# A change to a kernel

A Trainium2 kernel in raw Bass. Each change is traced through the code before it is run; then its result is given, and at the end why.

## The inputs

The reference program's inputs, by name, type and shape:

~~~text
L0_attn_x: float32 [16, 512, 128]
L0_attn_Wq: float32 [128, 128]
L0_attn_Wk: float32 [128, 32]
L0_attn_Wv: float32 [128, 32]
L0_attn_Wo: float32 [128, 128]
L0_ffn_Win: float32 [128, 64]
L0_ffn_bin_: float32 [64]
L0_ffn_W1: float32 [64, 16]
L0_ffn_b1: float32 [64, 16]
L0_ffn_W2: float32 [64, 16]
L0_ffn_b2: float32 [64]
L0_ffn_Wout: float32 [64, 128]
L0_ffn_bout: float32 [128]
L1_attn_W_toP: float32 [128, 64]
L1_attn_W_U: float32 [128, 64, 4]
L1_attn_W_F: float32 [128, 64]
L1_attn_W_V: float32 [64, 4]
L1_attn_W_lam: float32 [64, 64]
L1_attn_B_mat: float32 [64, 64]
L1_attn_C_mat: float32 [64, 64]
L1_attn_W_fromP: float32 [64, 128]
L1_ffn_gate_w: float32 [8, 128]
L1_ffn_w1: float32 [8, 128, 512]
L1_ffn_w2: float32 [8, 512, 128]
~~~

## The kernel

This version passes the check below. Parts that the changes do not touch are left out, as marked.

~~~python
from contextlib import ExitStack
import concourse.bass as bass
from concourse import mybir
F32 = mybir.dt.float32
BF16 = mybir.dt.bfloat16
U32 = mybir.dt.uint32
F32R = mybir.dt.float32r
ALU = mybir.AluOpType
ACT = mybir.ActivationFunctionType
AX = mybir.AxisListType
P = 128
NB = 16
T = 512
D = 128
C = T // P
EPS = 1e-5
NH, NKV = 16, 4
HD = D // NH
GH = NH // NKV
SCALE = HD ** -0.5
PARTS = 3
KEPT = [PARTS - j for j in range(PARTS)]
KFIRST = [sum(KEPT[:j]) for j in range(PARTS)]
KQ = sum(KEPT) * HD
KM = KQ + 2
HALF = P // 2
MASKED = -1.0e38
M = 64
# ... lines 29 to 31 left out
E = 8
F = 512
FC = F // P
K = 2 * T // E
PR = 64
W = 2
TURNS = NB // W
# ... lines 39 to 42 left out
class Constants:
    def __init__(self, nc, w, sb, sem):
        self.nc, self.w, self.h = nc, w, {}
        h = self.h
        for n, s, d in [
            ("nb1p", [P, HT], F32), ("w2d", [P, HT, M], F32), ("woutz", [P, W, D], F32), ("gbias", [P, len(HV)], F32),
            ("yrow", [P, D], F32), ("cosk", [W * NKV * HD, T], F32), ("sink", [W * NKV * HD, T], F32),
            ("selb", [P, 2 * P], BF16), ("maskb", [P, P], BF16),
            ("wtf", [P, P], F32), ("wlam", [P, PR], F32), ("bmat", [PR, PR], F32), ("wcw", [P, D], F32),
            ("b1w2", [P, HT], F32), ("csum", [P, len(HV)], F32), ("wv4", [P, M * 4], F32), ("ct", [PR, PR], F32),
        ]:
            h[n] = sb(n, s, d)
        packs = []
        for name, columns in (("pack", PACK), ("pack_late", PACK_LATE)):
            pack, first = sb(name, [P, sum(c for _, c in columns)], F32), 0
            for n, c in columns:
                h[n] = pack[:, first:first + c]
                first += c
            packs.append((pack[:], w[name]))
        self.of_ffn = [packs[0], (h["yrow"][:], w["bout"].to_broadcast([P, D]))]
        self.of_rope = [packs[1], (h["cosk"][:], w["cosk"]), (h["sink"][:], w["sink"])]
        self.of_scan = [(h["wv4"][:], w["wv4"].to_broadcast([P, M * 4])), (h["wtf"][:, M:P], w["wf"]), (h["wlam"][PR:P, :], w["wlam"]),
                        (h["bmat"][:], w["bmat"]), (h["ct"][:], w["ct"]), (h["wcw"][0:PR, :], w["wfromp"])]
        self.ffn_in, self.rope_in, self.scan_in = sem("ffn_in"), sem("rope_in"), sem("scan_in")
        self.zeroed, self.folded, self.summed, self.biased = sem("zeroed"), sem("folded"), sem("summed"), sem("biased")
        self.gbias_full, self.prepared = sem("gbias_full"), sem("prepared")
        self.wu_done, self.wt_done, self.wc_full, self.scan_done = sem("wu_done"), sem("wt_done"), sem("wc_full"), sem("scan_done")
    def load(self, sp, xres, x_in):
        def load_x(i):
            sp.dma_start(xres[:, i * W:(i + 1) * W, :].rearrange("p n (c d) -> p n c d", c=C),
                         self.w["x"][i * W:(i + 1) * W].rearrange("n (c p) d -> p n c d", p=P)).then_inc(x_in[i], 16)
        load_x(0)
        for dst, src in self.of_ffn:
            sp.dma_start(dst, src).then_inc(self.ffn_in, 16)
# ... lines 77 to 83 left out
    def arrived(self, eng):
        eng.wait_ge(self.ffn_in, 16 * len(self.of_ffn))
    def prepare(self, dve, bank):
        v, h = self.nc.vector, self.h
        b1w2, csum = h["b1w2"], h["csum"]
        self.arrived(dve)
# ... lines 90 to 92 left out
        for x, made in enumerate(HV.values()):
            part = v.tensor_reduce(csum[:, x:x + 1], b1w2[:, 0:made], AX.X, ALU.add)
# ... lines 95 to 101 left out
        for b in range(W):
            half = slice(b * M, (b + 1) * M)
            v.tensor_copy(h["woutz"][half, b, :], h["wout2"][half, :])
        v.tensor_scalar(h["yrow"][:], h["yrow"][:], 0.5, None, ALU.mult)
        dve.wait_ge(self.gbias_full, 1)
        v.tensor_scalar(h["gbias"][:], bank[:, 0:len(HV)], 0.5, None, ALU.mult).then_inc(self.prepared, 1)
        dve.wait_ge(self.prepared, 1)
    def fold_bias(self, pe, bank):
        pe.wait_ge(self.biased, 1)
        pe.matmul(bank[:, 0:len(HV)], self.h["pairsum"][:], self.h["csum"][:], start=True, stop=True).then_inc(self.gbias_full, 1)
    def prepare_scan(self, dve, bank):
        v, h = self.nc.vector, self.h
        v.tensor_copy(h["selb"][:], h["self"][:])
        v.tensor_copy(h["maskb"][:], h["maskf"][:])
        dve.wait_ge(self.scan_in, 16 * len(self.of_scan))
        v.tensor_tensor(h["wu"][:], h["wu"][:], h["wv4"][:], ALU.mult).then_inc(self.wu_done, 1)
        dve.wait_ge(self.wu_done, 1)
        v.tensor_reduce(h["wtf"][:, 0:M], h["wu"][:].rearrange("p (m a) -> p m a", a=4), AX.X, ALU.add).then_inc(self.wt_done, 1)
        dve.wait_ge(self.wt_done, 1)
        v.tensor_tensor(h["wtf"][:, 0:M], h["wtf"][:, 0:M], h["wtop"][:], ALU.add)
        dve.wait_ge(self.wc_full, 1)
        v.tensor_copy(h["wcw"][PR:P, :], bank[PR:P, 0:D]).then_inc(self.scan_done, 1)
        dve.wait_ge(self.scan_done, 1)
    def fold_out(self, pe, bank):
        pe.wait_ge(self.scan_in, 16 * len(self.of_scan))
        pe.matmul(bank[PR:P, 0:D], self.h["ct"][:], self.h["wcw"][0:PR, :], start=True, stop=True).then_inc(self.wc_full, 1)
class Norm:
    def __init__(self, nc, name, sb, sem, h, xres):
        self.nc, self.h, self.xres = nc, h, xres
        self.stats = sb(name + "_stats", [P, W * C, 6], F32)
        self.mv = sb(name + "_mv", [P, W * C, 2], F32)
        self.vare = sb(name + "_vare", [P, W * C], F32)
        self.less = sb(name + "_less", [P, W * C], F32)
        self.rstd = sb(name + "_rstd", [P, W * C], F32)
        self.shift = sb(name + "_shift", [P, W * C], F32)
        self.xhat = [sb(f"{name}_xhat{b}", [P, T], F32) for b in range(W)]
        self.stats_done, self.mv_done = sem(name + "_stats_done"), sem(name + "_mv_done")
        self.var_done, self.rstd_done, self.shift_done = sem(name + "_var_done"), sem(name + "_rstd_done"), sem(name + "_shift_done")
        self.xhat_done = sem(name + "_xhat_done")
        self.dve_turn, self.pool_turn = sem(name + "_dve_turn"), sem(name + "_pool_turn")
# ... lines 142 to 192 left out
class Gate:
    def __init__(self, nc, sb, sem, h, probs, bank):
        self.nc, self.h, self.probs, self.bank = nc, h, probs, bank
        self.each = probs[:].rearrange("p c (n e) -> p (c n) e", e=E)
        self.mx = sb("mx", [P, C * NB], F32)
        self.den = sb("den", [P, C * NB], F32)
        self.rden = sb("rden", [P, C * NB], F32)
        self.scored, self.read, self.maxed, self.lessened = sem("scored"), sem("scores_read"), sem("maxed"), sem("lessened")
        self.exp_done, self.summed, self.inverted = sem("exp_done"), sem("summed"), sem("inverted")
        self.probs_done = sem("probs_done")
    def tensor(self, pe, i, b, xhat_t):
        if b == 0:
            after(pe, self.read, i)
        for c in range(C):
            at = (b * C + c) * E
            mm = pe.matmul(self.bank[:, at:at + E], xhat_t[:, c * P:(c + 1) * P], self.h["gw"][:], start=True, stop=True)
        mm.then_inc(self.scored, 1)
    def keep(self, dve, i):
        dve.wait_ge(self.scored, (i + 1) * W)
        self.nc.vector.tensor_copy(self.probs[:, :, bass.ds(i * W * E, W * E)].rearrange("p c (b e) -> p b c e", b=W),
                                   self.bank[:, 0:W * C * E].rearrange("p (b c e) -> p b c e", b=W, c=C)).then_inc(self.read, 1)
# ... lines 214 to 216 left out
    def softmax(self, dve):
        v = self.nc.vector
        dve.wait_ge(self.read, TURNS)
        v.tensor_reduce(self.mx[:], self.each, AX.X, ALU.max).then_inc(self.maxed, 1)
# ... lines 221 to 223 left out
        v.tensor_reduce(self.den[:], self.each, AX.X, ALU.add).then_inc(self.summed, 1)
# ... lines 225 to 233 left out
def after(eng, sem, value):
    if not (isinstance(value, int) and value <= 0):
        eng.wait_ge(sem, value)
# ... lines 237 to 244 left out
        turn(r + 4, r + 3, r + 2, r + 1)
    turn(None, TURNS - 1, TURNS - 2, TURNS - 3)
    turn(None, None, TURNS - 1, TURNS - 2)
    turn(None, None, None, TURNS - 1)
def unrolled(turn):
# ... lines 250 to 256 stand in the diff
    gbias = h["gbias"][:, at:at + 1]
    with ExitStack() as tmp:
        t = lambda n, s, d: tmp.enter_context(nc.sbuf_tensor(f"{name}_{n}", s, d))
        s = lambda n: sem(f"{name}_{n}")
        bank = lambda n: tmp.enter_context(nc.psum_tensor(f"{name}_{n}_ps", [P, T], F32))
        if qkv:
            norm1 = Norm(nc, "n1", t, s, h, xres)
        norm2 = Norm(nc, "n2", t, s, h, xres)
        xhat_t = [t(f"xhat_t{b}", [P, T], F32) for b in range(W)]
        xhat2_t = [t(f"xhat2_t{b}", [P, T], F32) for b in range(W)]
# ... lines 267 to 273 stand in the diff
        xt2_ps = s_ps if qkv else y_ps
        x_loaded = s("x_loaded")
        xt_full, xt_read, s_full, s_read, hid_done, hid_a_done, hid_used = (
            s("xt_full"), s("xt_read"), s("s_full"), s("s_read"), s("hid_done"), s("hid_a_done"), s("hid_used"))
        g_read, bias_added, y_full, x_added, xt2_full, xt2_read = (
            s("g_read"), s("bias_added"), s("y_full"), s("x_added"), s("xt2_full"), s("xt2_read"))
        bias_turn = s("bias_turn")
        if qkv:
            KR = NKV * HD
            TILES = [(f"q{b}", P) for b in range(W)] + [("k", W * KR)]
            NT = len(TILES)
            OUT = [16] * W + [16 * W * PARTS]
            rot = {}
            for n, rows in TILES:
                rot[n] = dict(a=t(f"{n}a", [rows, T], F32), b=t(f"{n}b", [rows, T], F32),
                              parts=t(f"{n}parts", [rows, PARTS, T], BF16))
# ... lines 290 to 298 left out
        with nc.Block() as block:
            @block.sync
            def _(sp):
                if qkv:
                    constants.load(sp, xres, x_in)
                    for i in range(TURNS):
                        sp.wait_ge(x_in[i], 16)
                        sp.sem_inc(x_loaded, 1)
                def parts(i):
# ... lines 308 to 312 left out
                    for b in range(W):
                        rows = loads.k_dram[i * W + b].rearrange("(x p) t -> p x t", p=KR)
# ... lines 315 to 323 left out
                if qkv:
                    due = [(u, g) for u in range(2) for g in range(NKV)]
                    for i in range(TURNS):
                        parts(i)
                        if i == 1:
                            for u in range(2):
                                sp.wait_ge(loads.keys_set, u + 1)
# ... lines 331 to 345 left out
            def _(pe):
                def channels(i):
                    for j in range(HT):
                        for b in range(W):
# ... lines 350 to 353 left out
                            mm = pe.matmul(g_ps[b * M:(b + 1) * M, :], h["w2d"][:, j, :], hid[b][j][:],
                                           start=(j == 0), stop=(j == HT - 1))
                            if b == W - 1:
                                mm.then_inc(hid_used, 1)
                def output(i, tail):
                    pe.wait_ge(g_read, i + 1)
                    for b in range(W):
                        if qkv and tail is not None:
                            after(pe, rope_read, tail * 2 * NT)
                        for c in range(C):
                            mm = pe.matmul(y_ps[b][:, c * P:(c + 1) * P], g_t[:, c * P:(c + 1) * P], h["woutz"][:, b, :],
                                           start=True, stop=True)
                        mm.then_inc(y_full, 1)
# ... lines 367 to 374 left out
                def keys(i):
                    for j, wt in enumerate(("wk", "wks")):
                        pe.wait_ge(rope_read, i * 2 * NT + j + 1)
                        for b in range(W):
                            mm = pe.matmul(r_ps[j][b * KR:(b + 1) * KR, :], h[wt][:], xhat2_t[b][:], start=True, stop=True)
                        mm.then_inc(rope_full, 1)
                def values(i):
                    pe.wait_ge(rope_read, i * 2 * NT + 3)
                    for b in range(W):
                        for c in range(C):
                            mm = pe.matmul(r_ps[2][:, (b * C + c) * KR:(b * C + c + 1) * KR], xhat2_t[b][:, c * P:(c + 1) * P], h["wv"][:],
                                           start=True, stop=True)
                    mm.then_inc(v_full, 1)
# ... lines 388 to 391 left out
                def turn_first(head):
                    for b in range(W):
                        pe.wait_ge(norm1.xhat_done, head * W + b + 1)
                        transpose_chunks(pe, xt_ps[b], norm1.xhat[b], h["ident"]).then_inc(xt_full, 1)
                def project_in(head):
                    for b in range(W):
                        pe.wait_ge(xt_read, head * W + b + 1)
                        pe.matmul(s_ps[b][:], h["win2"][:], xhat_t[b][:], start=True, stop=True).then_inc(s_full, 1)
# ... lines 400 to 403 left out
                def turn_qkv(ahead, head, middle, tail):
                    if is_first(middle):
                        pe.wait_ge(constants.prepared, 1)
# ... lines 407 to 425 left out
                def turn_gate(ahead, head, middle, tail):
# ... lines 427 to 440 left out
                if qkv:
                    constants.arrived(pe)
                    constants.fold_bias(pe, r_ps[1])
                pipeline(pe, turn_qkv if qkv else turn_gate)
# ... lines 445 to 450 stand in the diff
            def _(act):
                a = nc.scalar
                def split(tail, steps):
                    for x in steps:
# ... lines 455 to 462 left out
                def turn(ahead, head, middle, tail):
                    if qkv and is_first(middle):
                        act.wait_ge(constants.prepared, 1)
# ... lines 466 to 472 left out
                    if head is not None:
                        for b in range(W):
                            act.wait_ge(xt_full, head * W + b + 1)
                            a.activation(xhat_t[b][:], xt_ps[b][:], ACT.Copy).then_inc(xt_read, 1)
                    if qkv and tail is not None and not is_first(tail):
                        split(tail - 1, LATE)
                    if head is not None:
                        for b in range(W):
                            act.wait_ge(s_full, head * W + b + 1)
                            a.activation(s_in[b][:], s_ps[b][:], ACT.Identity, bias=h["bin2"][:]).then_inc(s_read, 1)
                        for b in range(W):
                            act.wait_ge(s_read, head * W + b + 1)
# ... lines 485 to 511 left out
            def _(pool):
# ... lines 513 to 532 left out
                def turn(ahead, head, middle, tail):
                    if head is not None:
                        if qkv and is_first(head):
                            pool.wait_ge(constants.prepared, 1)
# ... lines 537 to 559 left out
            def _(dve):
                v = nc.vector
                def hidden(i, *parts):
                    for j in range(made):
                        for b in parts:
                            dve.wait_ge(s_read, i * W + b + 1)
# ... lines 566 to 568 left out
                def rope(i, x):
                    n, rows = TILES[x]
                    after(dve, parts_out[x], i * OUT[x])
                    for j, (dst, tab) in enumerate((("a", "cos"), ("b", "sin"))):
                        dve.wait_ge(rope_full, (i * NT + x) * 2 + j + 1)
                        v.tensor_tensor(rot[n][dst][:], r_ps[(2 * x + j) % 4][0:rows, :], h[tab + n[0]][:], ALU.mult).then_inc(rope_read, 1)
                def turn(ahead, head, middle, tail):
                    if ahead is not None and (qkv or not is_first(ahead)):
                        if qkv and isinstance(ahead, int):
                            dve.wait_ge(x_in[ahead], 16)
                        elif qkv:
                            dve.wait_ge(x_loaded, ahead + 1)
# ... lines 581 to 583 left out
                    if qkv and is_first(tail):
                        dve.wait_ge(constants.rope_in, 16 * len(constants.of_rope))
                    if middle is not None:
                        dve.wait_ge(bias_added, middle + 1)
                        for b in range(W):
                            dve.wait_ge(y_full, middle * W + b + 1)
                            v.tensor_tensor(xres[:, middle * W + b, :], y_ps[b][:], xres[:, middle * W + b, :], ALU.add).then_inc(x_added, 1)
# ... lines 591 to 599 left out
                    if qkv and tail is not None:
                        dve.wait_ge(v_full, tail + 1)
                        v.tensor_copy(v_all[:, bass.ds(tail * W, W), :],
                                      r_ps[2][:, 0:W * C * KR].rearrange("p (b x) -> p b x", b=W)).then_inc(v_read, 1)
                    if not qkv and tail is not None and not is_first(tail):
                        gate.keep(dve, tail - 1)
                    if not qkv and ahead is not None and not is_first(ahead):
                        norm1.apply_dve(dve, ahead, xt_full)
# ... lines 608 to 613 stand in the diff
class Loads:
    def __init__(self, sb, sem, q_dram, k_dram):
        self.q_dram, self.k_dram = q_dram, k_dram
        self.qr = [sb(f"qr{u}", [P, NH // 2 * T], BF16) for u in range(2)]
        self.kr = [sb(f"kr{u}", [P, NKV * T], BF16) for u in range(2)]
        self.arrived = [[sem(f"qk_in{u}{g}") for g in range(NKV)] for u in range(2)]
        self.keys_set = sem("keys_set")
    def clear(self, eng):
        for u in range(2):
            eng.memset(self.kr[u][:], 1.0).then_inc(self.keys_set, 1)
    def load(self, sp, n, u, g):
        q = self.q_dram[n].rearrange("(r g a s) t -> s g r a t", g=NKV, a=2, s=2)
        k = self.k_dram[n].rearrange("(r h) t -> r h t", h=NKV)
        for half in range(2):
            for j, kept in enumerate(KEPT):
                at = half * HALF + KFIRST[j] * HD
                sp.dma_start(self.qr[u][at:at + kept * HD, g * 2 * T:(g + 1) * 2 * T].rearrange("r (a t) -> r a t", a=2),
                             q[half, g, 0:kept * HD]).then_inc(self.arrived[u][g], 16)
            sp.dma_start(self.kr[u][half * HALF:half * HALF + KQ, g * T:(g + 1) * T], k[:, g, :]).then_inc(self.arrived[u][g], 16)
LA = 3
X_TILES = [[(0, j, 0)] for j in range(GH)] + [[(1, j, 0), (3, j, 384)] for j in range(GH)] + \
          [[(2, i, 0), (2, i + 2, 256)] for i in range(GH // 2)]
NX = len(X_TILES)
S_TILES = [(3, (0, 1)), (3, (2, 3)), (2, (0, 1)), (2, (2, 3)), (1, (0, 1, 2, 3)), (0, (0, 1, 2, 3))]
NS = len(S_TILES)
S_AFTER = {0: 0, 2: 1, 3: 2, 5: 3, 6: 4, 8: 5}
NG = NKV // 2
# ... lines 641 to 647 stand in the diff
        ps = lambda n, s, d: tmp.enter_context(nc.psum_tensor(f"at_{n}_ps", s, d))
        s = lambda n: sem(f"at_{n}")
# ... lines 650 to 669 stand in the diff
        pool_turn = s("pool_turn")
        def schedule(eng, first, step, flush):
            first()
            step(0, 0, 0)
            with eng.Fori(0, NB // 2 - 2) as i:
# ... lines 675 to 685 left out
        FIRST, LAST = (0, 0, 0), (NB - 1, 1, NB // 2 - 1)
        def use(n, g, rows):
            if is_first(n):
                return LA - 1 + g + (0 if rows else 1)
# ... lines 690 to 692 left out
        with nc.Block() as block:
            @block.sync
            def _(sp):
                def maxima(n, u, r, g):
                    sp.wait_ge(m2_done, n * NKV + g + 1)
                    sp.dma_start(m_dram[u].rearrange("a r q -> r a q")[g * GH * C:(g + 1) * GH * C], m_parts[g % 2][:]).then_inc(m_stored, 16)
                    sp.wait_ge(m_stored, (n * NKV + g + 1) * 16)
                    for half in range(2):
                        sp.dma_start(qr[u][half * HALF + KQ:half * HALF + KM, g * 2 * T:(g + 1) * 2 * T].rearrange("a (x t) -> a x t", x=2),
                                     m_dram[u].rearrange("a (g x s c) q -> s g a x (c q)", g=NKV, x=2, s=2)[half, g]).then_inc(m_in[u][g], 16)
                def first():
                    for g in range(LA - 1):
                        maxima(*FIRST, g)
                def step(n, u, r):
                    for g in range(NKV):
                        ahead = later(n, u, r, g, LA - 1)
                        if ahead is not None:
                            maxima(*ahead)
                        if not (isinstance(n, int) and n + 2 >= NB):
                            sp.wait_ge(x_full, (n * NKV + g + 1) * NX)
                            loads.load(sp, n + 2, u, g)
# ... lines 714 to 739 stand in the diff
                    after(pe, x_read, (n * NKV + g) * NX + i - 1)
                    rows = slice(i % 2 * HALF, i % 2 * HALF + KM)
                    for c, j, at in X_TILES[i]:
                        q0 = (g * 2 + j // 2) * T
                        mm = pe.matmul(x_ps[i % 2][:, at:at + T - c * P], kr[u][rows, g * T + c * P:g * T + (c + 1) * P],
                                       qr[u][rows, q0 + c * P:q0 + T], start=True, stop=True)
                    mm.then_inc(x_full, 1)
                def weigh(n, u, g, chunks):
                    if chunks[0] == 0 and g == 0:
                        pe.wait_ge(va_done, n + 1)
                    if chunks[0] == 0 and g % 2 == 0:
                        after(pe, o_copied, n * NG + g // 2)
# ... lines 752 to 754 left out
                    for c, j, i, at in order:
                        mm = pe.matmul(o_ps[32 * j:32 * j + 32, c * P:T], va[u][:, c, g, :], p_sb[g % 2][:, i, at:at + T - c * P],
                                       start=(c == 0 and g % 2 == 0), stop=(c == 3 and g % 2 == 1))
                    if chunks[-1] == 3:
                        mm.then_inc(pv_done, 1)
                def max_rows(n, u, r, g, at):
                    pe.wait_ge(s_read, (n * NKV + g + 1) * NS)
                    after(pe, misc_read, at)
                    pe.transpose(misc[0:GH * C, 0:P], negmax[u][:, g * GH:(g + 1) * GH, :].rearrange("p j c -> p (j c)"),
                                 h["ident"][:]).then_inc(misc_full, 1)
# ... lines 765 to 768 left out
                def turn_normal(at):
                    pe.wait_ge(misc_read, at)
                    for c in range(C):
                        mm = pe.transpose(misc[:, c * P:(c + 1) * P], o_n[:, c, :], h["ident"][:])
                    mm.then_inc(misc_full, 1)
                def project(at):
                    pe.wait_ge(misc_read, at)
                    for c in range(C):
                        mm = pe.matmul(misc[:, c * P:(c + 1) * P], o_nt[:, c * P:(c + 1) * P], h["wo"][:], start=True, stop=True)
                    mm.then_inc(misc_full, 1)
                def step(n, u, r):
                    for g in range(NKV):
                        ahead, ahead_rows = later(n, u, r, g, LA), later(n, u, r, g, LA - 1)
# ... lines 782 to 788 stand in the diff
                                weigh(n, u, g - 1, WEIGH[i])
                            elif i in WEIGH and not is_first(n):
                                weigh(n - 1, 1 - u, NKV - 1, WEIGH[i])
                            if i == MISC_AT and g == 3:
                                turn_output(n, 0, use(n, g, False))
                            elif i == MISC_AT and not is_first(n):
                                if g == 0:
                                    turn_output(n - 1, 1, use(n, g, False))
                                elif g == 1:
                                    turn_normal(use(n, g, False))
# ... lines 799 to 809 stand in the diff
                    for chunks in WEIGH.values():
                        weigh(n, u, NKV - 1, chunks)
                    turn_output(n, 1, done)
                    turn_normal(done + 1)
                    project(done + 2)
                first()
# ... lines 816 to 819 left out
            def _(act):
                a = nc.scalar
                def copy_rows(n, g, at):
                    act.wait_ge(misc_full, at + 1)
                    after(act, m2_done, n * NKV + g - 1)
                    a.activation(m_row[g % 2][:], misc[0:GH * C, 0:P], ACT.Copy).then_inc(misc_read, 1)
# ... lines 826 to 831 left out
                def step(n, u, r):
                    for g in range(NKV):
                        ahead_rows = later(n, u, r, g, LA - 1)
                        after(act, pv_done, n * NKV + g - 1)
                        for i in range(NX):
                            act.wait_ge(x_full, (n * NKV + g) * NX + i + 1)
                            a.activation(p_sb[g % 2][:, i, :], x_ps[i % 2][:], ACT.Exp, scale=SCALE).then_inc(x_read, 1)
# ... lines 839 to 846 left out
                def first():
# ... lines 848 to 855 left out
            def _(pool):
# ... lines 857 to 873 left out
                def step(n, u, r):
                    for g in range(NKV):
                        ahead_rows = later(n, u, r, g, LA - 1)
                        for i in range(1, NX, 2):
                            pool.wait_ge(x_read, (n * NKV + g) * NX + i + 1)
# ... lines 879 to 888 left out
                def first():
# ... lines 890 to 897 left out
                    pool.wait_ge(ones_done, 2)
                    values(0, 0, 0)
                    for g in range(LA - 1):
                        max_parts(0, g, g)
                schedule(pool, first, step, lambda: next_norm.root(pool, 0))
# ... lines 903 to 919 stand in the diff
                    v.reciprocal(rden[:], o[:, :, :, DEN:DEN + 2]).then_inc(o_rden, 1)
                    dve.wait_ge(o_rden, n * NG + p + 1)
                    for x in range(2):
                        first = (2 * p + x) * GH * HD
                        norm = v.tensor_tensor(o_n[:, :, first:first + GH * HD].rearrange("p c (j d) -> p c j d", d=HD),
                                               o[:, :, :, x * HD:(x + 1) * HD],
                                               rden[:, :, :, x].unsqueeze(3).to_broadcast([P, C, GH, HD]), ALU.mult)
                    norm.then_inc(misc_read, 1)
                def add_output(n, at):
                    dve.wait_ge(misc_full, at + 1)
                    v.tensor_tensor(xres[:, n, :], misc[:], xres[:, n, :], ALU.add).then_inc(misc_read, 1)
                def step(n, u, r):
                    for g in range(NKV):
# ... lines 933 to 939 stand in the diff
                            normalise(n - 1, 1, use(n, g, False))
# ... lines 941 to 949 stand in the diff
                    normalise(LAST[0], 1, done)
                    next_norm.apply_dve(dve, 0, None)
                    add_output(LAST[0], done + 2)
                schedule(dve, first, step, flush)
def split_weights(nc, block, sb, sem, h, weights, keep_rows):
    raw = [sb(f"raw{j}", [P, E, F], F32) for j in range(len(weights))]
# ... lines 956 to 976 left out
BY_PE = tuple(k for k in range(E) if k not in BY_DMA)
def choose_tokens(nc, sb, sem, h, probs, name, keep_rows, weights=None):
    local = sb(f"{name}_local", [K, NB * E], F32)
    rows = sb(f"{name}_rows", [K, NB * E], U32)
    weight = sb(f"{name}_weight", [K, NB * E], F32)
    with ExitStack() as tmp:
# ... lines 983 to 992 left out
        with nc.Block() as block:
# ... lines 994 to 1009 left out
            def _(dve):
# ... lines 1011 to 1028 left out
                v.tensor_copy(rows[:], tps[1][:]).then_inc(tables, 1)
# ... lines 1030 to 1032 left out
def experts_layer(nc, sem, h, xres, xn_dram, sum_dram, probs, name, out, weights=None, next_norm=None):
    U = 2
    S = E
# ... lines 1036 to 1038 left out
    with ExitStack() as tmp:
        t = lambda n, s, d: tmp.enter_context(nc.sbuf_tensor(f"{name}_{n}", s, d))
        ps = lambda n, s: tmp.enter_context(nc.psum_tensor(f"{name}_{n}_ps", s, F32))
# ... lines 1042 to 1049 left out
        local, rows, weight = choose_tokens(nc, lambda n, sh, d: tmp.enter_context(nc.sbuf_tensor(n, sh, d)), sem, h, probs, name,
                                            keep_rows, weights)
        loc_c, wgt_c = two("loc_c", [K, U], F32), two("wgt_c", [K, U], F32)
        x_in = [[t(f"x_in{k}{u}", [K, D], F32) for u in range(U)] for k in range(S)]
# ... lines 1054 to 1102 left out
        with nc.Block() as block:
            @block.gpsimd
            def _(pool):
                AHEAD = 4
                def gather(i, k):
                    after(pool, t_full, i * S + k - AHEAD + 1)
                    for u in range(U):
                        at = (i * U + u) * E + k
                        nc.gpsimd.indirect_dma_start(
                            out=x_in[k][u][:], out_offset=None, in_=xn_dram,
                            in_offset=bass.IndirectOffsetOnAxis(ap=rows[:, at:at + 1], axis=0)).then_inc(gathered[k][u], 16)
# ... lines 1114 to 1135 left out
            def _(pe):
                def transpose(i, k, q):
                    after(pe, xl_done, q)
                    for u in range(U):
                        pe.wait_ge(gathered[k][u], i * 16 + 16)
                        mm = pe.transpose(t_ps[:, u * K:(u + 1) * K], x_in[k][u][:], h["ident"][:])
                    mm.then_inc(t_full, 1)
                def up(i, k, q):
                    pe.wait_ge(xl_done, q + 1)
                    pairs = [(h["w1_hi"], x_hi), (h["w1_hi"], x_lo), (h["w1_lo"], x_hi)]
                    for half in range(2):
                        after(pe, gelu_done, (q - 1) * 2 + half + 1)
                        for f in range(HC):
                            at = (half * HC + f) * P
                            for j, (w1, x) in enumerate(pairs):
                                mm = pe.matmul(h_ps[half][:, f, :], w1[:, k, at:at + P], x[k % 2][:], start=(j == 0), stop=(j == len(pairs) - 1))
                        mm.then_inc(h_full, 1)
                def down(i, k, q):
                    after(pe, yt_read, q)
                    pairs = [(h["w2_hi"], hid_hi), (h["w2_hi"], hid_lo), (h["w2_lo"], hid_hi)]
                    for f in range(FC):
                        if f % HC == 0:
                            pe.wait_ge(hl_done, q * 2 + f // HC + 1)
                        for j, (w2, x) in enumerate(pairs):
                            mm = pe.matmul(yt_ps[:], w2[:, k, f * D:(f + 1) * D], x[k % 2][:, f, :], start=(f == 0 and j == 0),
                                           stop=(f == FC - 1 and j == len(pairs) - 1))
                    mm.then_inc(yt_full, 1)
                def transpose_back(i, k, q):
                    pe.wait_ge(yt_read, q + 1)
                    after(pe, yl_done, q)
                    for u in range(U):
                        mm = pe.transpose(y_ps[:, u, :], y_t[k % 2][:, u * K:(u + 1) * K], h["ident"][:])
                    mm.then_inc(y_full, 1)
                def give_back(i, k, q):
# ... lines 1170 to 1175 left out
                    for u in range(U):
                        pe.matmul(acc[u][:], y_hi[k % 2][:, u, :], hot[k % 2][:, u, :], start=(k == BY_PE[0]), stop=False, skip_group_check=True)
                        mm = pe.matmul(acc[u][:], y_lo[k % 2][:, u, :], hot[k % 2][:, u, :], start=False, stop=(k == BY_PE[-1]),
                                       skip_group_check=True)
                    mm.then_inc(returned, 1)
# ... lines 1181 to 1190 left out
            def _(act):
# ... lines 1192 to 1195 left out
                def gelu(i, k, q):
                    for half in range(2):
# ... lines 1198 to 1200 left out
                        a.activation(hid_hi[k % 2][:, half * HC:(half + 1) * HC, :], h_ps[half][:], ACT.Gelu).then_inc(gelu_done, 1)
# ... lines 1202 to 1228 left out
            def _(dve):
# ... lines 1230 to 1233 left out
                def split_hid(i, k, q):
                    for half in range(2):
                        chunks = slice(half * HC, (half + 1) * HC)
                        dve.wait_ge(gelu_done, q * 2 + half + 1)
# ... lines 1238 to 1288 left out
def scan_layer(nc, sem, h, xres, xn_dram, probs, norm1):
    with ExitStack() as tmp:
        t = lambda n, s, d: tmp.enter_context(nc.sbuf_tensor(f"sc_{n}", s, d))
        s = lambda n: sem(f"sc_{n}")
        bank = lambda n: tmp.enter_context(nc.psum_tensor(f"sc_{n}_ps", [P, T], F32))
# ... lines 1294 to 1299 left out
        xt_ps, tf_ps, y_ps = [[bank(f"{n}{b}") for b in range(W)] for n in ("xt", "tf", "y")]
# ... lines 1301 to 1307 left out
        with nc.Block() as block:
# ... lines 1309 to 1318 left out
            def _(pe):
                def turn(ahead, head, middle, tail):
# ... lines 1321 to 1327 left out
                    if head is not None:
                        for b in range(W):
# ... lines 1330 to 1332 left out
                            transpose_chunks(pe, xt_ps[b], norm1.xhat[b], h["ident"]).then_inc(xt_full, 1)
# ... lines 1334 to 1341 left out
                    if middle is not None:
                        for b in range(W):
                            pe.wait_ge(scanned, middle * W + b + 1)
                            for c in range(C):
                                mm = pe.matmul(y_ps[b][:, c * P:(c + 1) * P], ts[middle % 2][b][:, c * P:(c + 1) * P], h["wcw"][:], start=True, stop=True)
                            mm.then_inc(y_full, 1)
                    if tail is not None:
                        for b in range(W):
                            pe.wait_ge(norm2.xhat_done, tail * W + b + 1)
                            transpose_chunks(pe, xt_ps[b], norm2.xhat[b], h["ident"]).then_inc(xt2_full, 1)
# ... lines 1352 to 1358 left out
            def _(act):
                a = nc.scalar
                def turn(ahead, head, middle, tail):
# ... lines 1362 to 1365 left out
                    if head is not None:
                        for b in range(W):
                            act.wait_ge(xt_full, head * W + b + 1)
                            a.activation(xhat_t[b][:], xt_ps[b][:], ACT.Copy).then_inc(xt_read, 1)
# ... lines 1370 to 1378 left out
                    if tail is not None:
                        for b in range(W):
                            act.wait_ge(xt2_full, tail * W + b + 1)
                            a.activation(xhat2_t[b][:], xt_ps[b][:], ACT.Copy).then_inc(xt2_read, 1)
# ... lines 1383 to 1393 left out
            def _(dve):
                v = nc.vector
                def turn(ahead, head, middle, tail):
# ... lines 1397 to 1405 left out
                    if middle is not None:
                        for b in range(W):
                            dve.wait_ge(y_full, middle * W + b + 1)
                            v.tensor_tensor(xres[:, middle * W + b, :], y_ps[b][:], xres[:, middle * W + b, :], ALU.add).then_inc(x_added, 1)
# ... lines 1410 to 1416 left out
def program(nc, w, out):
    with ExitStack() as ctx:
        sb = lambda n, s, d: ctx.enter_context(nc.sbuf_tensor(n, s, d))
        sem = lambda n: ctx.enter_context(nc.semaphore(n))
        dram = lambda n, s, d: nc.dram_tensor(n, s, d, kind="Internal").ap()
        q_dram = dram("q_parts", [NB, PARTS * P, T], BF16)
        k_dram = dram("k_parts", [NB, KQ * NKV, T], BF16)
        xn_dram = dram("xn", [NB * T, D], F32)
        sum_dram = [dram(f"sums{u}", [NB * T, D], F32) for u in range(2)]
        xres = sb("xres", [P, NB, T], F32)
        v_all = sb("v_all", [P, NB, C * 32], F32)
        probs = sb("probs", [P, C, NB * E], F32)
        x_in = [sem(f"x_in{i}") for i in range(TURNS)]
        constants = Constants(nc, w, sb, sem)
        h = constants.h
        def layer(build, *args, **kw):
            sems = []
            def sem(n):
                sems.append(nc.alloc_semaphore(name=n))
                return sems[-1]
            build(nc, sem, h, xres, *args, **kw)
            nc.clear_and_free_semaphores(sems)
            nc.all_engine_barrier()
# ... lines 1440 to 1447 stand in the diff
        layer(experts_layer, xn_dram, sum_dram, probs, "e1", None, weights=(w["w1e"], w["w2e"]), next_norm=of_scan)
        layer(scan_layer, xn_dram, probs, of_scan)
        layer(experts_layer, xn_dram, sum_dram, probs, "e2", out)
_OUTS = [((16, 512, 128), 'float32')]
def layouts(i):
    import numpy as np
    a = {k: np.ascontiguousarray(v) for k, v in i.items()}
    half = HD // 2
    wq = a["L0_attn_Wq"].reshape(D, NH, HD).transpose(0, 2, 1)
    wk = a["L0_attn_Wk"].reshape(D, NKV, HD).transpose(0, 2, 1)
    swap = np.r_[half:HD, 0:half]
# ... lines 1459 to 1482 left out
    at = np.arange(P)
# ... lines 1484 to 1513 left out
~~~

## The check

Each version is built for the chip and then run in the instruction-level simulator with its race detector on. The run must end, and the outputs must be finite and agree with the reference within bounds. A version can fail by a data race, a semaphore race, a deadlock, NaN or inf, wrong values, a read of memory that it has not written, or a refusal by the build. The simulator fills memory that was never written with NaN and refuses most reads of bytes that still belong to an earlier tile.

## Change 1, to the kernel above

~~~diff
--- before.py
+++ after.py
@@ -250,7 +250,7 @@
     at = lambda n: n if 0 <= n < TURNS else None
     for n in range(TURNS + 3):
         turn(at(n), at(n - 1), at(n - 2), at(n - 3))
-def mlp_layer(nc, sem, h, xres, tail_kind, name, x_in=None, constants=None, loads=None, v_all=None,
+def mlp_layer(nc, sem, h, xres, tail_kind, name, x_in=None, constants=None, loads=None, tops=None, v_all=None,
               xn_dram=None, probs=None, norm1=None):
     qkv = tail_kind == "qkv"
     made, at = HV[tail_kind], list(HV).index(tail_kind)
@@ -267,7 +267,10 @@
         s_in = [t(f"s{b}", [P, T], F32) for b in range(W)]
         hid = [[t(f"hid{b}{j}", [P, T], F32) for j in range(HT)] for b in range(W)]
         g_t = t("g_t", [P, T], F32)
-        xt_ps, s_ps = [bank(f"xt{b}") for b in range(W)], [bank(f"s{b}") for b in range(W)]
+        if qkv:
+            xt_ps, s_ps = [[pair[:, b * T:(b + 1) * T] for b in range(W)] for pair in tops.s_ps]
+        else:
+            xt_ps, s_ps = [bank(f"xt{b}") for b in range(W)], [bank(f"s{b}") for b in range(W)]
         r_ps = [bank(f"r{j}") for j in range(4)]
         g_ps = xt_ps[0] if qkv else r_ps[1]
         y_ps = [r_ps[3], r_ps[0]]
@@ -445,6 +448,8 @@
                 if qkv:
                     pe.wait_ge(rope_read, TURNS * 2 * NT)
                     constants.fold_out(pe, r_ps[3])
+                    for k in range(NS):
+                        tops.scores(pe, 0, 0, 0, 0, k, 0)
                 else:
                     score(TURNS - 1)
             @block.scalar
@@ -608,6 +613,8 @@
                 pipeline(dve, turn)
                 if qkv:
                     constants.prepare_scan(dve, r_ps[3])
+                    for k in range(NS):
+                        tops.reduce(dve, 0, 0, 0, 0, k)
                 else:
                     gate.keep(dve, TURNS - 1)
                     gate.softmax(dve)
@@ -641,7 +648,45 @@
 DEN = 2 * HD
 WEIGH = {1: (0,), 4: (1,), 7: (2, 3)}
 ROWS_AT, OUTPUT_AT, MISC_AT, PARTS_AT = 4, 7, 9, 7
-def attention(nc, sem, h, xres, loads, v_all, next_norm):
+class Maxima:
+    def __init__(self, nc, sb, ps, sem, h, loads):
+        self.nc, self.h, self.loads = nc, h, loads
+        self.s_ps = [ps(f"s{j}", [P, 2 * T], F32) for j in range(2)]
+        self.negmax = [sb(f"negmax{u}", [P, NH, C], F32) for u in range(2)]
+        self.s_full, self.s_read = sem("s_full"), sem("s_read")
+    def scores(self, pe, n, u, r, g, k, first):
+        h, s_ps, qr, kr = self.h, self.s_ps, self.loads.qr, self.loads.kr
+        if k == 0:
+            pe.wait_ge(self.loads.arrived[u][g], (r + 1) * 2 * (PARTS + 1) * 16)
+        c, heads = S_TILES[k]
+        w = (c + 1) * P
+        after(pe, self.s_read, (n * NKV + g) * NS + k - 1)
+        for a in range(len(heads) // 2):
+            pair = []
+            for half in (first, 1 - first):
+                rows = slice(half * HALF, half * HALF + KQ)
+                q0 = (g * 2 + (heads[0] + 2 * a) // 2) * T + c * P
+                pair.append((slice(half * HALF, (half + 1) * HALF), half * T + a * w))
+                pe.matmul(s_ps[k % 2][:, half * T + a * w:half * T + (a + 1) * w], qr[u][rows, q0:q0 + P],
+                          kr[u][rows, g * T:g * T + w], start=True, stop=False)
+            for x in range(2):
+                for rows, at in pair:
+                    at += w - P + x * HALF
+                    mm = pe.matmul(s_ps[k % 2][:, at:at + HALF], h["selb"][rows, x * P:(x + 1) * P],
+                                   h["maskb"][rows, x * HALF:(x + 1) * HALF], start=False, stop=x == 1)
+        mm.then_inc(self.s_full, 1)
+    def reduce(self, dve, n, u, r, g, k):
+        c, heads = S_TILES[k]
+        w, h0 = (c + 1) * P, g * GH + heads[0]
+        dve.wait_ge(self.s_full, (n * NKV + g) * NS + k + 1)
+        scored = self.s_ps[k % 2][:].rearrange("p (s x) -> p s x", s=2)[:, :, 0:len(heads) // 2 * w]
+        if len(heads) == 2:
+            out = self.negmax[u][:, h0:h0 + 2, c]
+        else:
+            scored = scored.rearrange("p s (a w) -> p a s w", w=w)
+            out = self.negmax[u][:, h0:h0 + GH, c].rearrange("p (a s) -> p a s", s=2)
+        self.nc.vector.tensor_reduce(out, scored, AX.X, ALU.max, negate=True).then_inc(self.s_read, 1)
+def attention(nc, sem, h, xres, loads, tops, v_all, next_norm):
     m_dram = nc.dram_tensor("row_max", [2, 2, NH * C, P], BF16, kind="Internal").ap()
     with ExitStack() as tmp:
         t = lambda n, s, d: tmp.enter_context(nc.sbuf_tensor(f"at_{n}", s, d))
@@ -650,20 +695,19 @@
         qr, kr, qk_in = loads.qr, loads.kr, loads.arrived
         va = [t(f"va{u}", [P, C, NKV, 32], F32) for u in range(2)]
         p_sb = [t(f"p{j}", [P, NX, T], F32) for j in range(2)]
-        negmax = [t(f"negmax{u}", [P, NH, C], F32) for u in range(2)]
+        negmax, s_read = tops.negmax, tops.s_read
         m_row = [t(f"m_row{j}", [GH * C, P], F32) for j in range(2)]
         m_parts = [t(f"m_parts{j}", [GH * C, 2, P], BF16) for j in range(2)]
         o_t = [t(f"o_t{j}", [P, T], F32) for j in range(2)]
         rden = t("rden", [P, C, GH, 2], F32)
         o_n = t("o_n", [P, C, D], F32)
         o_nt = t("o_nt", [P, T], F32)
-        s_ps = [ps(f"s{j}", [P, 2 * T], F32) for j in range(2)]
         x_ps = [ps(f"x{j}", [P, T], F32) for j in range(2)]
         o_ps = ps("o", [P, T], F32)
         misc = ps("misc", [P, T], F32)
         m_in = [[s(f"m_in{u}{g}") for g in range(NKV)] for u in range(2)]
         ones_done, va_done = s("ones_done"), s("va_done")
-        s_full, s_read, x_full, x_read = s("s_full"), s("s_read"), s("x_full"), s("x_read")
+        x_full, x_read = s("x_full"), s("x_read")
         p_masked, pv_done, o_copied, o_rden = s("p_masked"), s("pv_done"), s("o_copied"), s("o_rden")
         misc_full, misc_read = s("misc_full"), s("misc_read")
         m1_done, m2_done, m_stored = s("m1_done"), s("m2_done"), s("m_stored")
@@ -714,26 +758,6 @@
                 schedule(sp, first, step, lambda: None)
             @block.tensor
             def _(pe):
-                def scores(n, u, r, g, k, first):
-                    if k == 0:
-                        pe.wait_ge(qk_in[u][g], (r + 1) * 2 * (PARTS + 1) * 16)
-                    c, heads = S_TILES[k]
-                    w = (c + 1) * P
-                    after(pe, s_read, (n * NKV + g) * NS + k - 1)
-                    for a in range(len(heads) // 2):
-                        pair = []
-                        for half in (first, 1 - first):
-                            rows = slice(half * HALF, half * HALF + KQ)
-                            q0 = (g * 2 + (heads[0] + 2 * a) // 2) * T + c * P
-                            pair.append((slice(half * HALF, (half + 1) * HALF), half * T + a * w))
-                            pe.matmul(s_ps[k % 2][:, half * T + a * w:half * T + (a + 1) * w], qr[u][rows, q0:q0 + P],
-                                      kr[u][rows, g * T:g * T + w], start=True, stop=False)
-                        for x in range(2):
-                            for rows, at in pair:
-                                at += w - P + x * HALF
-                                mm = pe.matmul(s_ps[k % 2][:, at:at + HALF], h["selb"][rows, x * P:(x + 1) * P],
-                                               h["maskb"][rows, x * HALF:(x + 1) * HALF], start=False, stop=x == 1)
-                    mm.then_inc(s_full, 1)
                 def less_max(n, u, r, g, i):
                     if i == 0:
                         pe.wait_ge(m_in[u][g], (r + 1) * 2 * 16)
@@ -782,7 +806,7 @@
                         for i in range(NX):
                             less_max(n, u, r, g, i)
                             if ahead is not None and i in S_AFTER:
-                                scores(*ahead, S_AFTER[i], (i + 1) % 2)
+                                tops.scores(pe, *ahead, S_AFTER[i], (i + 1) % 2)
                             if i == ROWS_AT and ahead_rows is not None:
                                 max_rows(*ahead_rows, use(n, g, True))
                             if i in WEIGH and g:
@@ -799,11 +823,10 @@
                                 else:
                                     project(use(n, g, False))
                 def first():
-                    for g in range(LA):
+                    for g in range(1, LA):
+                        max_rows(*FIRST, g - 1, g - 1)
                         for k in range(NS):
-                            scores(*FIRST, g, k, 0)
-                        if g:
-                            max_rows(*FIRST, g - 1, g - 1)
+                            tops.scores(pe, *FIRST, g, k, 0)
                 def flush():
                     n, u, r = LAST
                     done = use(n, NKV - 1, False) + 1
@@ -903,17 +926,6 @@
             @block.vector
             def _(dve):
                 v = nc.vector
-                def maxima(n, u, r, g, k):
-                    c, heads = S_TILES[k]
-                    w, h0 = (c + 1) * P, g * GH + heads[0]
-                    dve.wait_ge(s_full, (n * NKV + g) * NS + k + 1)
-                    scored = s_ps[k % 2][:].rearrange("p (s x) -> p s x", s=2)[:, :, 0:len(heads) // 2 * w]
-                    if len(heads) == 2:
-                        out = negmax[u][:, h0:h0 + 2, c]
-                    else:
-                        scored = scored.rearrange("p s (a w) -> p a s w", w=w)
-                        out = negmax[u][:, h0:h0 + GH, c].rearrange("p (a s) -> p a s", s=2)
-                    v.tensor_reduce(out, scored, AX.X, ALU.max, negate=True).then_inc(s_read, 1)
                 def normalise(n, p, at):
                     dve.wait_ge(misc_full, at + 1)
                     o = misc[:].rearrange("p (c j e) -> p c j e", c=C, e=32)
@@ -933,7 +945,7 @@
                         ahead = later(n, u, r, g, LA)
                         if ahead is not None:
                             for k in range(NS):
-                                maxima(*ahead, k)
+                                tops.reduce(dve, *ahead, k)
                         if g == 3:
                             normalise(n, 0, use(n, g, False))
                         elif g == 0 and not is_first(n):
@@ -941,9 +953,9 @@
                         elif g == 2 and not is_first(n):
                             add_output(n - 1, use(n, g, False))
                 def first():
-                    for g in range(LA):
+                    for g in range(1, LA):
                         for k in range(NS):
-                            maxima(*FIRST, g, k)
+                            tops.reduce(dve, *FIRST, g, k)
                 def flush():
                     done = use(LAST[0], NKV - 1, False) + 1
                     moments(dve, next_norm, 0)
@@ -1440,8 +1452,10 @@
         of_ffn, of_scan = (Norm(nc, n, sb, sem, h, xres) for n in ("ffn_n1", "scan_n1"))
         with ExitStack() as both:
             loads = Loads(lambda n, s, d: both.enter_context(nc.sbuf_tensor(n, s, d)), sem, q_dram, k_dram)
-            layer(mlp_layer, "qkv", "m1", x_in=x_in, constants=constants, loads=loads, v_all=v_all)
-            layer(attention, loads, v_all, of_ffn)
+            tops = Maxima(nc, lambda n, s, d: both.enter_context(nc.sbuf_tensor(n, s, d)),
+                          lambda n, s, d: both.enter_context(nc.psum_tensor(n, s, d)), sem, h, loads)
+            layer(mlp_layer, "qkv", "m1", x_in=x_in, constants=constants, loads=loads, tops=tops, v_all=v_all)
+            layer(attention, loads, tops, v_all, of_ffn)
         layer(mlp_layer, "gate", "m2", xn_dram=xn_dram, probs=probs, norm1=of_ffn)
         for n in ("w1_hi", "w1_lo", "w2_hi", "w2_lo"):
             h[n] = sb(n, [P, E, F], F32R)
~~~

### Trace

1. The diff, hunk by hunk.
   - `mlp_layer` gains the argument `tops`.
   - For qkv, `xt_ps` and `s_ps` become views of `tops.s_ps[0]` and `tops.s_ps[1]`. For gate they stay as `bank(...)`.
   - The m1 PE stream ends with six `tops.scores(pe, 0, 0, 0, 0, k, 0)` after `fold_out`.
   - The m1 DVE stream ends with six `tops.reduce(...)` after `prepare_scan`.
   - The new class `Maxima` holds two PSUM tensors [128, 1024] fp32, `negmax`, `s_full`, `s_read`, and the bodies of the old `scores` and `maxima`.
   - `attention` takes `negmax` and `s_read` from it and drops its own copies, including `s_ps` and `s_full`.
   - `attention` removes the local `scores` and `maxima`, and `step` calls the methods.
   - PE `first` runs g = 1, 2 with `max_rows(g - 1)` before the scores. DVE `first` runs g = 1, 2.
   - `program` makes `tops` inside `both` and passes it to both layers.

2. PSUM space. `Maxima` takes 2 x 4096 bytes per partition, which is 4 banks. In m1, `r_ps` adds 4, giving 8 of 8. In attention, x (2), o (1) and misc (1) add 4, again 8. `both` closes before the gate layer allocates. The space fits.

3. Views. `pair[:, b * T:(b + 1) * T]` starts at byte 0 or 2048, so each view is one whole bank. xt0 and xt1 are the halves of tensor 0, and s0 and s1 are the halves of tensor 1. `g_ps = xt_ps[0]` is sliced `[b * M:(b + 1) * M, :]`. `pack[:, first:first + c]` already yields views indexed in the same way. No matmul crosses a bank: for k = 0, w = 512 and each half starts at `half * T`. For c = 1, a = 1, w = 256, the range is 256..511.

4. Semaphore values. `arrived[0][0]` needs (0+1)*2*4*16 = 128. `Loads.load` issues 2 x (3+1) DMAs of 16, which is 128, the full total. `s_full` and `s_read` come from the outer `sem`, and `layer` clears only its own list, so both are 6 on entry to attention. The g = 1, k = 0 trip waits for `s_read` >= 5 on PE and for `s_full` >= 7 on DVE. Both continue the count correctly.

5. Order in PE `first`. g = 1: `max_rows(..., 0, 0)` waits for `s_read` >= 6, already met, then scores g = 1 follow. g = 2: `max_rows(..., 1, 1)` waits for `s_read` >= 12, which DVE supplies from the g = 1 scores alone, and for `misc_read` >= 1 from the copy of row 0. Scores g = 2 follow. Neither wait needs a later PE instruction. The main loop then starts at g = 3 with LA = 3. No cycle appears. A middle trip, n = 5, g = 0, asks for scores of (5, g 3): `after(s_read, 23*6 + k - 1)`, the same arithmetic as before.

6. Reuse of the m1 banks. Do the new scores overwrite xt or s views that are still being read? `output` waits `g_read`, which covers xt0 as `g_ps`. ACT writes `xhat2_t` out of `xt2_ps`, and `keys` multiplies it. The PE wait for `xt2_read` lies in omitted lines. The printed `pe.wait_ge(rope_read, TURNS * 2 * NT)` comes after all ropes, and their inputs were computed from `xhat2_t`, so those ACT reads are over. Reads of xt by ACT belong to earlier turns and were followed by `s_full` work. The banks are free on the printed evidence.

7. Operands of the new matmuls. Each score reads `qr`, `kr`, `h["selb"]` and `h["maskb"]`. The first two are covered by `arrived[0][0]` >= 128; the DMAs write rows 0..47 and 64..111, which are the rows read.
   Who writes `selb` and `maskb`? `prepare_scan` on DVE: `v.tensor_copy(h["selb"][:], h["self"][:])` and `v.tensor_copy(h["maskb"][:], h["maskf"][:])`. These run after `pipeline(dve, turn)` in the same layer and carry no increment. Formerly their only score readers sat in attention, behind the end of the block and `nc.all_engine_barrier()`.

8. Which PE wait now orders the selb and maskb reads after those copies? In sequence:
   - `pe.wait_ge(rope_read, TURNS * 2 * NT)`: incremented by ropes inside the pipeline, before the copies.
   - `pe.wait_ge(self.scan_in, ...)` in `fold_out`: incremented by DMAs that load constants.
   - `arrived[0][0]`: incremented by DMAs for sequence 0, whose source comes from rope parts, not from these copies.
   - `after(pe, self.s_read, k - 1)` for n = g = 0: k = 0 gives -1 and k = 1 gives 0, so `after` emits nothing.
   - k = 2 waits for `s_read` >= 1, from the first `reduce`, which follows `prepare_scan`. Only from here is PE behind the copies.

9. Could the `wc_full` handshake close it? It runs the other way: PE increments `wc_full` in `fold_out`, and DVE waits for it. `scan_done` is incremented after the copies, but only DVE waits for it. Both functions are printed whole, and the PE tail from `rope_read` to the scores is printed whole, so no hidden wait fits between them. The engines are independent processors ordered only through semaphores, as the Trainium skill's architecture overview states.

10. Consequence. For k = 0 and k = 1, the matmuls reading `selb[rows, x * P:...]` and `maskb` have no order with the DVE writes of the same SBUF bytes. If PE is early, it reads bytes never written. The likely timing has DVE copying right after its last value copy, while PE first runs `fold_out` and two 512-column score matmuls. The values may therefore be in place, but the pair stays unordered.

11. DVE side. `reduce` waits `s_full` >= k + 1 before reading. It reads both banks of one tensor while PE may write the other tensor. k + 2 waits for `s_read` >= k + 1. These accesses are ordered. `negmax[0]` is next read in attention after the barrier.

12. Weighing. Counts, banks and attention order hold. The one fault is the missing edge from the selb and maskb copies to the first two score tiles in m1, present on every schedule. The detector is expected to report a race between the DVE write and the PE read. A less likely first symptom is a read of unwritten memory, if PE gets there ahead of the copies.

Verdict before the run: it fails with a data race (chance of passing: 5 in 100).

### Result

The version failed with a data race.

~~~text
RaceCondition: Single-core race (core 0)
READ(maskb) without proper synchronization with prior op WRITE(maskb) which is DVE instruction #460, but this READ is only synchronized with DVE instructions through #457.
Prior Instruction I-2253 : DVE TensorCopy out=[dt.bfloat16@maskb_set:[[128, 128], [1, 128]]] in=[dt.float32@pack_set+866:[[1739, 128], [1, 128]]] 
Current Instruction I-784 :  PE Matmult out=[dt.float32@s0_set+384:[[1024, 128], [1, 64]]] in=[dt.bfloat16@maskb_set:[[128, 64], [1, 64]], dt.bfloat16@selb_set:[[256, 64], [1, 128]]] start_tensor_calc=False stop_tensor_calc=False tile_size=(64, 128) tile_position=(0, 0) 
~~~

## Trying a fix

Steps 7 and 8 found it: WRITE(maskb), DVE #460 (I-2253), is the `maskb` copy in `prepare_scan`; the READ, I-784 at s0_set+384, is the first score tile's mask matmul, which PE orders only behind DVE #457. `wu_done`, incremented after both copies, supplies the edge.

~~~diff
--- before.py
+++ after.py
@@ -449,4 +449,5 @@
                     pe.wait_ge(rope_read, TURNS * 2 * NT)
                     constants.fold_out(pe, r_ps[3])
+                    pe.wait_ge(constants.wu_done, 1)
                     for k in range(NS):
                         tops.scores(pe, 0, 0, 0, 0, k, 0)
~~~

The `wu` multiply increments `wu_done` after both DVE copies, so every added score follows them. DVE reaches that increment needing only `scan_in`, and PE has already issued `fold_out`, so no cycle appears. No semaphore, increment or memory is added. What remains is a second race that the first hid, likely over the shared xt and s banks or the keys' left-out loading lines; the printed waits make that unlikely. Chance of passing: 88 in 100.

The patched version passed the check.

The pass confirms in the simulator that waiting for `wu_done` orders the added scores behind both mask copies, and that no second fault shows there; the patched version was not run on a chip. The patch cures the fault. It holds the first scores back past the `wu` multiply too, slightly more than the copies need, and keeps the whole change. A wait for `scan_done` would also do, still later. The second race that the forecast named as the remaining risk, and called unlikely, rested partly on left-out lines; none appeared.

## Why change 1 failed

The deciding rule, from the Trainium skill's architecture overview, is that engines run in parallel and are ordered only by semaphores. Before the change, the end of m1's block and `nc.all_engine_barrier()` stood between the mask copies and every score that read them. A chip has the same missing edge and could read mask bytes before the copies have written them; whether its timing would expose this was not run.

The trace in hindsight. The trace's forecast was right, and steps 7 to 9 decided it. Recounted: 2*4*16 = 128; `s_read` is 6 after six reduces; g = 1, k = 0 waits for 5, and `s_full` for 7; banks 4 + 4 = 8 in both layers; the waits for k = 0 and 1 are -1 and 0. Step 6 rested partly on left-out lines about `xt2_read`; the patched version's pass supports its conclusion in the simulator. The same pass settles the space, view and count doubts of steps 2 to 5 there. Step 10's guess about likely timing is not run on a chip. The trace named no second fault, and none appeared.

To carry over. When work moves from a later block into an earlier one, list every operand it reads, constants included, and every buffer it overwrites. For each, find what orders the moved work behind the earlier writers, and for a buffer also behind the earlier readers, such as a wait, direct or through another engine, an explicit drain, or an earlier barrier; the old block-end barrier may have been the only one.
